# A change to a kernel

A Trainium2 kernel in raw Bass. Each change is traced through the code before it is run; then its result is given, and at the end why.

## The inputs

From the reference program:

~~~python
kernel_name = 'mk_gnn_resnorm_d1_gnn_r8_a3c55a'
~~~

The reference program's inputs, by name, type and shape:

~~~text
x: float32 [12500, 128]
src: int32 [400000]
dst: int32 [400000]
edge_attr_4: float32 [400000, 4]
L0_gnn_agg_W: float32 [128, 128]
L0_gnn_agg_b: float32 [128]
L0_gnn_edge_W1: float32 [4, 128]
L0_gnn_edge_b1: float32 [128]
L0_gnn_edge_W2: float32 [128, 1]
L0_gnn_edge_b2: float32 [1]
L0_gnn_upd_W1: float32 [256, 128]
L0_gnn_upd_b1: float32 [128]
L0_gnn_upd_W2: float32 [128, 128]
L0_gnn_upd_b2: float32 [128]
L0_gnn_ln_g: float32 [128]
L0_gnn_ln_b: float32 [128]
L0_gnn_res_W: float32 [128, 128]
~~~

## The kernel

This version passes the check below. Parts that the changes do not touch are left out, as marked.

~~~python
from contextlib import ExitStack
import concourse.bass as bass
from concourse import mybir
def gnn_layer(nc, x, src, dst, edge_attr, agg_w, agg_b, edge_w1, edge_b1, edge_w2, edge_b2,
              upd_w1, upd_b1, upd_w2, upd_b2, ln_g, ln_b, res_w, out):
    F32 = mybir.dt.float32
    BF16 = mybir.dt.bfloat16
    I32 = mybir.dt.int32
    ALU = mybir.AluOpType
    ACT = mybir.ActivationFunctionType
    AX = mybir.AxisListType
    P = 128
    N, D = x.shape
    E, A = edge_attr.shape
    J = 25
    C = E // (P * J)
    W = -(-N // P)
    TAIL = N - (W - 1) * P
    GW = 4
    G = W // GW
    GL = W - G * GW
    S = 5
    T = J // S
    Q = [0, 1, 2, 0, 1, 0]
    KB = T * len(Q) * A
    BANKS = [[g + T * b for b in range(GW)] for g in range(T)] + [[20, 21, 22, 23], [24]]
    HG = len(BANKS)
    DC = D + 1
    EPS = 1e-5
    assert C * P * J == E and C % 2 == 1 and G % 2 == 0 and GL == 2 and J % S == 0
    assert S == GW + 1 and J == sum(map(len, BANKS)) and KB <= P
    z_dram = nc.dram_tensor("z_nodes", [N, D], F32).ap()
    src_c = src.rearrange("(c p j) -> c p j", p=P, j=J)
    dst_c = dst.rearrange("(c p j) -> c p j", p=P, j=J)
    dst_rows = dst.rearrange("(c e) -> c e", e=P * J)
    attr_c = edge_attr.rearrange("(c p j) a -> c p (j a)", p=P, j=J)
    def group_rows(t, i):
        return t[bass.ds(i * (GW * P), GW * P), :].rearrange("(w p) f -> p w f", p=P)
    ctx = ExitStack()
    with ctx:
        def sb(name, shape, dt=F32):
            return ctx.enter_context(nc.sbuf_tensor(name, shape, dt))
        def sem(name):
            return ctx.enter_context(nc.semaphore(name))
        ident = sb("ident", [P, P])
        ident_b = sb("ident_b", [P, P], BF16)
        iota_i = sb("iota_i", [P, P], I32)
        iota_f = sb("iota_f", [P, P])
        base_i = sb("base_i", [P, W], I32)
        base_f = sb("base_f", [P, W])
# ... lines 51 to 61 left out
        w_e2 = sb("w_e2", [P, 1])
# ... lines 63 to 71 left out
        x_in = [sb(f"x_in{p}", [P, GW, D]) for p in range(2)]
        yT = [sb(f"yT{p}", [P, GW * P]) for p in range(2)]
        z_sb = [sb(f"z_sb{p}", [P, GW, D]) for p in range(2)]
        dst_tab = sb("dst_tab", [C, P * J], I32)
        mm_f = sb("mm_f", [C, 2])
        mm_i = sb("mm_i", [C, 2], I32)
        mm_w = sb("mm_w", [C, 2], I32)
        span_f = sb("span_f", [C, 2])
        span_i = sb("span_i", [1, C, 2], I32)
        src_sb = [sb(f"src_sb{p}", [P, J], I32) for p in range(2)]
        dst_sb = [sb(f"dst_sb{p}", [P, J], I32) for p in range(2)]
        attr_sb = [sb(f"attr_sb{p}", [P, J, A]) for p in range(2)]
        attr_r = [sb(f"attr_r{k}", [P, J, A]) for k in range(2)]
        attr_q = [sb(f"attr_q{p}", [P, J, len(Q), A], BF16) for p in range(2)]
        attrT = sb("attrT", [KB, S * P], BF16)
        e_h = [sb(f"e_h{p}", [P, GW * P]) for p in range(2)]
        tanh_e = sb("tanh_e", [P, J])
        e_w = [sb(f"e_w{p}", [P, J]) for p in range(2)]
        dst_f = sb("dst_f", [P, J])
        dst_loc = sb("dst_loc", [P, J])
        ring = sb("ring", [P, J, D])
        msg = [sb(f"msg{p}", [P, J, DC]) for p in range(2)]
        onehot = sb("onehot", [P, J, P])
        acc = sb("acc", [P, W + 1, DC])
        cnt = sb("cnt", [P, W])
        rcnt = sb("rcnt", [P, W])
        agg_n = [msg[p][:, 0:GW, 0:D] for p in range(2)]
        xb = [msg[p][:, GW:2 * GW, 0:D] for p in range(2)]
        ctr = [msg[p][:, 2 * GW:3 * GW, 0:D] for p in range(2)]
        fin = [msg[p][:, 3 * GW:4 * GW, 0:D] for p in range(2)]
        hT = e_h
        res = z_sb
        stats = [[sb(f"stats{k}{p}", [P, GW, 6]) for p in range(2)] for k in range(2)]
        mv = [[sb(f"mv{k}{p}", [P, GW, 2]) for p in range(2)] for k in range(2)]
# ... lines 106 to 108 left out
        banks = [ctx.enter_context(nc.psum_tensor(f"banks{b}", [P, 1024], F32)) for b in range(4)]
        bank = [banks[b // 2][:, (b % 2) * 512:(b % 2) * 512 + 512] for b in range(8)]
        psXT, psA, psZ = bank[0:2], bank[2:4], bank[4:6]
        psAttr, psEw, psHid, psAgg, psTab = bank[0].bitcast(BF16), bank[1], bank[2:4], banks[2], bank[6]
        psU, psH, psN = bank[0:2], bank[2:4], bank[4:6]
        first_in = sem("first_in")
        w_in = sem("w_in")
# ... lines 116 to 119 left out
        pool_const = sem("pool_const")
# ... lines 121 to 129 left out
        z_ready = sem("z_ready")
        z_out = [sem(f"z_out{p}") for p in range(2)]
        tab_step = sem("tab_step")
        span_f_ready = sem("span_f_ready")
        span_mm = sem("span_mm")
        span_ready = sem("span_ready")
        src_in = [sem(f"src_in{p}") for p in range(2)]
        dst_in = [sem(f"dst_in{p}") for p in range(2)]
        attr_in = [sem(f"attr_in{p}") for p in range(2)]
        attr_step = sem("attr_step")
        attr_ready = sem("attr_ready")
# ... lines 141 to 143 left out
        e_h_ready = sem("e_h_ready")
        ew_mm = sem("ew_mm")
        tanh_ready = sem("tanh_ready")
        e_w_ready = sem("e_w_ready")
        dst_f_ready = sem("dst_f_ready")
        gathered = [sem(f"gathered{s}") for s in range(S)]
        scaled = sem("scaled")
        loc_ready = sem("loc_ready")
        onehot_ready = sem("onehot_ready")
        onehot_used = sem("onehot_used")
        chunk_used = sem("chunk_used")
        acc_added = sem("acc_added")
        rcnt_ready = sem("rcnt_ready")
# ... lines 157 to 173 left out
        FIRST_IN = 16 * 3
        WEIGHTS_IN = 16 * 9
        BEFORE_LAST = 16 * (G // 2)
        LO = G * GW * P
        def small(i, least=2):
            return isinstance(i, int) and i < least
        def over_groups(eng, stages):
            lag = max(k for _, k in stages)
            first = lag + 2 + lag % 2
            for t in range(first):
                for f, k in stages:
                    if t >= k:
                        f(t - k, (t - k) % 2)
            with eng.Fori(first, G - 1, 2) as t:
                for odd in range(2):
                    for f, k in stages:
                        f(t + (odd - k), (odd - k) % 2)
            for t in range(G, G + 1 + lag):
                for f, k in stages:
                    if t - k <= G:
                        f(t - k, (t - k) % 2, *([True] if t - k == G else []))
        block = ctx.enter_context(nc.Block())
        @block.sync
        def _(sp):
            def load_x(i, p, last=False):
                if last:
                    sp.wait_ge(tail_zero, 1)
                    sp.dma_start(x_in[p][:, 0, :], x[LO:LO + P, :]).then_inc(x_ready[p], 16)
                    sp.dma_start(x_in[p][0:TAIL, 1, :], x[LO + P:N, :]).then_inc(x_ready[p], 16)
                    return
                if not small(i):
                    sp.wait_ge(xT_mm, i - 1)
                sp.dma_start(x_in[p][:, :, :], group_rows(x, i)).then_inc(x_ready[p], 16)
            def load_attr(c, p):
                if not small(c):
                    sp.wait_ge(attr_ready, c - 1)
                sp.dma_start(attr_sb[p][:, :, :].rearrange("p j a -> p (j a)"),
                             attr_c[bass.ds(c, 1), :, :].rearrange("o p j -> (o p) j")).then_inc(attr_in[p], 16)
            sp.dma_start(w_agg[:, :], agg_w).then_inc(first_in, 16)
            load_x(0, 0)
            load_x(1, 1)
            load_attr(0, 0)
            load_attr(1, 1)
            for i in range(2, 4):
                load_x(i, i % 2)
            R = C // 8 * 8
            sp.dma_start(dst_tab[0:R, :], dst_rows[0:R, :]).then_inc(tab_in, 16)
            sp.dma_start(dst_tab[R:C, :], dst_rows[R:C, :]).then_inc(tab_in, 16)
            with sp.Fori(4, G - 1, 2) as g:
                load_x(g, 0)
                load_x(g + 1, 1)
            load_x(G, 0, last=True)
            def load_src(c, p):
                if not small(c):
                    sp.wait_ge(scaled, S * (c - 1))
                sp.dma_start(src_sb[p][:, :],
                             src_c[bass.ds(c, 1), :, :].rearrange("o p j -> (o p) j")).then_inc(src_in[p], 16)
            def load_dst(c, p):
                if not small(c):
                    sp.wait_ge(dst_f_ready, c - 1)
                sp.dma_start(dst_sb[p][:, :],
                             dst_c[bass.ds(c, 1), :, :].rearrange("o p j -> (o p) j")).then_inc(dst_in[p], 16)
            for p in range(2):
                load_src(p, p)
                load_dst(p, p)
            load_attr(2, 0)
            load_attr(3, 1)
            with sp.Fori(2, C - 4, 2) as c:
                for p in range(2):
                    load_attr(c + (2 + p), p)
                    load_src(c + p, p)
                    load_dst(c + p, p)
            load_attr(C - 1, 0)
            for c in range(C - 3, C):
                load_src(c, c % 2)
                load_dst(c, c % 2)
            def load_xo(i, p, last=False):
                if not small(i):
                    sp.wait_ge(xb_ready, i - 1)
                if last:
                    sp.dma_start(x_in[p][:, 0, :], x[LO:LO + P, :]).then_inc(xo_in[p], 16)
                    sp.dma_start(x_in[p][0:TAIL, 1, :], x[LO + P:N, :]).then_inc(xo_in[p], 16)
                else:
                    sp.dma_start(x_in[p][:, :, :], group_rows(x, i)).then_inc(xo_in[p], 16)
# ... lines 258 to 269 left out
        def _(pool):
            nc.gpsimd.memset(ident[:, :], 0.0).then_inc(pool_const, 1)
            pool.wait_ge(pool_const, 1)
            nc.gpsimd.affine_select(out=ident[:, :], in_=ident[:, :], compare_op=ALU.not_equal, fill=1.0, base=0,
                                    pattern=[[-1, P]], channel_multiplier=1).then_inc(pool_const, 1)
            nc.gpsimd.iota(iota_i[:, :], [[1, P]], base=0, channel_multiplier=0).then_inc(pool_const, 1)
            nc.gpsimd.iota(base_i[:, :], [[P, W]], base=0, channel_multiplier=0).then_inc(pool_const, 1)
            nc.gpsimd.memset(minus_half[:, :], -0.5).then_inc(pool_const, 1)
            for p in range(2):
                nc.gpsimd.memset(msg[p][:, :, D:DC], 1.0).then_inc(pool_const, 1)
            nc.gpsimd.memset(acc[:, :, :], 0.0).then_inc(pool_const, 1)
            pool.wait_ge(z_out[0], BEFORE_LAST + 32)
            pool.wait_ge(z_out[1], BEFORE_LAST)
            count = pool.alloc_register("segments_read")
            pool.reg_mov(count, 0)
            def gather_chunk(c, p):
                pool.wait_ge(src_in[p], 8 * (c - p) + 16)
                for s in range(S):
                    if not small(c, 1):
                        pool.reg_add(count, count, 1)
                        pool.wait_ge(pool_const, 5)
                        pool.wait_ge(scaled, count)
                    for j in range(s * T, s * T + T):
                        nc.gpsimd.indirect_dma_start(
                            out=ring[:, j, :], out_offset=None, in_=z_dram[:, :],
                            in_offset=bass.IndirectOffsetOnAxis(ap=src_sb[p][:, j:j + 1], axis=0),
                        ).then_inc(gathered[s], 16)
            gather_chunk(0, 0)
            gather_chunk(1, 1)
            with pool.Fori(2, C - 2, 2) as c:
                gather_chunk(c, 0)
                gather_chunk(c + 1, 1)
            gather_chunk(C - 1, 0)
            def shift_x(i, p, last=False):
                nw = GL if last else GW
                pool.wait_ge(xo_in[p], (BEFORE_LAST + 32) if last else 8 * (i - p) + 16)
                if not small(i):
                    pool.wait_ge(r_ready, i - 1)
                nc.gpsimd.tensor_tensor(xb[p][:, 0:nw, :], x_in[p][:, 0:nw, :],
                                        b_row[:, :].unsqueeze(1).to_broadcast([P, nw, D]),
                                        ALU.add).then_inc(xb_ready, 1)
            def inv_std(k):
                def stage(i, p, last=False):
                    nw = GL if last else GW
                    pool.wait_ge(var_ready[k], i + 1)
                    if k == 1 and not small(i):
                        pool.wait_ge(res_ready, i - 1)
                    nc.gpsimd.tensor_tensor(rstd[k][p][:, 0:nw], var_e[k][p][:, 0:nw], minus_half[:, 0:nw],
                                            ALU.pow).then_inc(rstd_ready[k], 1)
                return stage
            pool.wait_ge(rcnt_ready, 2)
            over_groups(pool, [(inv_std(0), 1), (inv_std(1), 2), (shift_x, 0)])
        @block.scalar
        def _(act):
# ... lines 324 to 359 left out
            def edge_step(c, p):
                later = not small(c, 1)
                act.wait_ge(attr_mm, c + 1)
                if later:
                    act.wait_ge(hid_mm, HG * c)
                nc.scalar.copy(attrT[:, :], psAttr[0:KB, 0:S * P]).then_inc(attrT_ready, 1)
                for g in range(HG):
                    n = len(BANKS[g]) * P
                    act.wait_ge(hid_mm, HG * c + g + 1)
                    if g >= 2:
                        act.wait_ge(ew_mm, HG * c + g - 1)
                    elif later:
                        act.wait_ge(ew_mm, HG * c)
                    nc.scalar.activation(e_h[g % 2][:, 0:n], psHid[g % 2][:, 0:n], ACT.Silu,
                                         bias=b_e1[:, :]).then_inc(e_h_ready, 1)
                act.wait_ge(ew_mm, HG * c + HG)
                nc.scalar.activation(tanh_e[:, :], psEw[:, 0:J], ACT.Tanh, bias=b_e2h[:, :],
                                     scale=0.5).then_inc(tanh_ready, 1)
                act.wait_ge(tanh_ready, c + 1)
                nc.scalar.activation(e_w[p][:, :], tanh_e[:, :], ACT.Copy, bias=0.5, scale=0.5).then_inc(e_w_ready, 1)
            def scale_step(c, p):
                act.wait_ge(e_w_ready, c + 1)
                if not small(c):
                    act.wait_ge(chunk_used, c - 1)
                for s in range(S):
                    act.wait_ge(gathered[s], (c + 1) * (16 * T))
                    for j in range(s * T, s * T + T):
                        ins = nc.scalar.activation(msg[p][:, j, 0:D], ring[:, j, :], ACT.Copy,
                                                   scale=e_w[p][:, j:j + 1])
                    ins.then_inc(scaled, 1)
            edge_step(0, 0)
            edge_step(1, 1)
# ... lines 392 to 435 left out
        def _(pe):
# ... lines 437 to 464 left out
            def edge_net(c, p):
                later = not small(c, 1)
                pe.wait_ge(attr_ready, c + 1)
                if later:
                    pe.wait_ge(attrT_ready, c)
                for b in range(S):
                    mm = nc.tensor.transpose(psAttr[0:KB, b * P:b * P + P],
                                             attr_q[p][:, b * T:b * T + T, :, :].rearrange("p t q a -> p (t q a)"),
                                             ident_b[:, :])
                mm.then_inc(attr_mm, 1)
                pe.wait_ge(attrT_ready, c + 1)
                if later:
                    pe.wait_ge(e_h_ready, HG * c)
                def hidden(g):
                    to = psHid[g % 2]
                    if g < T:
                        mm = nc.tensor.matmul(to[:, 0:GW * P], w_e1b[:, g, :], attrT[:, 0:GW * P],
                                              start=True, stop=True)
                    else:
                        for n, j in enumerate(BANKS[g]):
                            mm = nc.tensor.matmul(to[:, n * P:n * P + P], w_e1b[:, j % T, :],
                                                  attrT[:, (j // T) * P:(j // T) * P + P], start=True, stop=True)
                    mm.then_inc(hid_mm, 1)
                hidden(0)
                hidden(1)
                if later:
                    pe.wait_ge(tanh_ready, c)
                for g in range(HG):
                    pe.wait_ge(e_h_ready, HG * c + g + 1)
                    for n, j in enumerate(BANKS[g]):
                        mm = nc.tensor.matmul(psEw[:, j:j + 1], e_h[g % 2][:, n * P:n * P + P],
                                              w_e2[:, :], start=True, stop=True)
                    mm.then_inc(ew_mm, 1)
                    if g + 2 < HG:
                        hidden(g + 2)
            visit = pe.alloc_register("pe_visit")
            pe.reg_mov(visit, 0)
            win = [pe.alloc_register("pe_win_lo"), pe.alloc_register("pe_win_hi")]
            def aggregate(c, p):
                pe.wait_ge(scaled, S * c + S)
                pe.load(win, span_i[0:1, bass.ds(c, 1), :])
                lo = pe.snap(win[0], min_val=0, max_val=W - 1)
                hi = pe.snap(win[1], min_val=1, max_val=W)
                with pe.Fori(lo, hi, 1) as w:
                    v = pe.snap(visit, min_val=0, max_val=W * C)
                    pe.wait_ge(acc_added, v + 1)
                    for s in range(S):
                        pe.wait_ge(onehot_ready, v * S + s + 1)
                        for j in range(s * T, s * T + T):
                            mm = nc.tensor.matmul(psAgg[:, bass.ds((v % 2) * 512, DC)], onehot[:, j, :],
                                                  msg[p][:, j, :], start=(j == 0), stop=(j == J - 1))
                        mm.then_inc(onehot_used, 1)
                    pe.reg_add(visit, visit, 1)
                pe.wait_ge(onehot_used, pe.snap(visit, min_val=0, max_val=W * C) * S + S)
                pe.sem_inc(chunk_used, 1)
            edge_net(0, 0)
            edge_net(1, 1)
            pe.wait_ge(span_f_ready, 2)
            for k in range(2):
                mm = nc.tensor.matmul(psTab[0:1, k * P:k * P + C], span_f[:, k:k + 1], ident[0:C, 0:C],
                                      start=True, stop=True)
            mm.then_inc(span_mm, 1)
            pe.wait_ge(span_ready, 2)
            edge_net(2, 0)
            aggregate(0, 0)
            edge_net(3, 1)
            aggregate(1, 1)
            with pe.Fori(3, C - 3, 2) as c:
                edge_net(c + 1, 0)
                aggregate(c - 1, 0)
                edge_net(c + 2, 1)
                aggregate(c, 1)
            edge_net(C - 1, 0)
            aggregate(C - 3, 0)
            aggregate(C - 2, 1)
            aggregate(C - 1, 0)
            def update1(i, p, last=False):
                nw = GL if last else GW
                pe.wait_ge(agg_ready, i + 1)
                if not small(i):
                    pe.wait_ge(u_ready, i - 1)
                nc.tensor.matmul(psU[p][:, 0:nw * P], w_u1x[:, :], xT[:, bass.ds(i * (GW * P), nw * P)],
                                 start=True, stop=False)
                for w in range(nw):
                    mm = nc.tensor.matmul(psU[p][:, w * P:w * P + P], agg_n[p][:, w, :], ident[:, :],
                                          start=False, stop=(w == nw - 1))
                mm.then_inc(u_mm, 1)
# ... lines 552 to 560 left out
            def transpose_h(i, p, last=False):
                pe.wait_ge(hT_ready, i + 1)
                if not small(i):
                    pe.wait_ge(ctr_ready, i - 1)
                for w in range(GL if last else GW):
                    mm = nc.tensor.transpose(psN[p][:, w * P:w * P + P], hT[p][:, w * P:w * P + P], ident[:, :])
                mm.then_inc(n_mm, 1)
            over_groups(pe, [(update1, 0), (update2, 1), (transpose_h, 2)])
        @block.vector
        def _(dve):
            nc.vector.memset(w_e1b[:, :, :], 0.0).then_inc(w_e1_split, 1)
            dve.wait_ge(w_e1_in, 32)
            nc.vector.tensor_copy(w_e1p[0][:, :], w_e1[:, :]).then_inc(tab_step, 1)
            dve.wait_ge(tab_step, 1)
            nc.vector.tensor_tensor(w_e1r[0][:, :], w_e1[:, :], w_e1p[0][:, :], ALU.subtract).then_inc(w_e1_split, 1)
            dve.wait_ge(w_e1_split, 2)
            nc.vector.tensor_copy(w_e1p[1][:, :], w_e1r[0][:, :]).then_inc(w_e1_split, 1)
# ... lines 578 to 581 left out
            nc.vector.tensor_copy(w_e1p[2][:, :], w_e1r[1][:, :]).then_inc(w_e1_split, 1)
            dve.wait_ge(pool_const, 4)
            nc.vector.tensor_copy(ident_b[:, :], ident[:, :]).then_inc(dve_const, 1)
            nc.vector.tensor_copy(iota_f[:, :], iota_i[:, :]).then_inc(dve_const, 1)
            nc.vector.tensor_copy(base_f[:, :], base_i[:, :]).then_inc(dve_const, 1)
            nc.vector.tensor_scalar(b_e2h[:, :], b_e2[:, :], 0.5, None, ALU.mult).then_inc(dve_const, 1)
            def split_attr(c, p):
                a, q = attr_sb[p], attr_q[p]
                def copies(k):
                    return [P, J, k, A]
                dve.wait_ge(attr_in[p], 8 * (c - p) + 16)
                if not small(c):
                    dve.wait_ge(attr_mm, c - 1)
                nc.vector.tensor_copy(q[:, :, 0:3, :], a[:, :, :].unsqueeze(2).to_broadcast(copies(3))).then_inc(attr_step, 1)
                dve.wait_ge(attr_step, c * 4 + 1)
                nc.vector.tensor_tensor(attr_r[0][:, :, :], a[:, :, :], q[:, :, 0, :], ALU.subtract).then_inc(attr_step, 1)
                dve.wait_ge(attr_step, c * 4 + 2)
                nc.vector.tensor_copy(q[:, :, 3:5, :], attr_r[0][:, :, :].unsqueeze(2).to_broadcast(copies(2))).then_inc(attr_step, 1)
                dve.wait_ge(attr_step, c * 4 + 3)
                nc.vector.tensor_tensor(attr_r[1][:, :, :], attr_r[0][:, :, :], q[:, :, 3, :], ALU.subtract).then_inc(attr_step, 1)
                dve.wait_ge(attr_step, c * 4 + 4)
                nc.vector.tensor_copy(q[:, :, 5, :], attr_r[1][:, :, :]).then_inc(attr_ready, 1)
# ... lines 604 to 616 left out
                nc.vector.tensor_copy(z_sb[p][:, 0:nw, :].rearrange("p w f -> p (w f)"),
                                      psZ[p][:, 0:nw * P]).then_inc(z_ready, 1)
            over_groups(dve, [(evacuate_xT, 0), (evacuate_z, 2)])
            dve.wait_ge(tab_in, 32)
            nc.vector.tensor_reduce(mm_f[:, 0:1], dst_tab[:, :], AX.X, ALU.min).then_inc(tab_step, 1)
            nc.vector.tensor_reduce(mm_f[:, 1:2], dst_tab[:, :], AX.X, ALU.max).then_inc(tab_step, 1)
            dve.wait_ge(tab_step, 3)
            nc.vector.tensor_copy(mm_i[:, :], mm_f[:, :]).then_inc(tab_step, 1)
            dve.wait_ge(tab_step, 4)
            nc.vector.tensor_scalar(mm_w[:, :], mm_i[:, :], P.bit_length() - 1, None,
                                    ALU.arith_shift_right).then_inc(tab_step, 1)
            dve.wait_ge(tab_step, 5)
            nc.vector.tensor_copy(span_f[:, 0:1], mm_w[:, 0:1]).then_inc(span_f_ready, 1)
            nc.vector.tensor_scalar(span_f[:, 1:2], mm_w[:, 1:2], 1, None, ALU.add).then_inc(span_f_ready, 1)
            nc.vector.memset(psAgg[:, 512:512 + DC], 0.0).then_inc(dve_const, 1)
            dve.wait_ge(span_mm, 1)
            for k in range(2):
                nc.vector.tensor_copy(span_i[0:1, :, k], psTab[0:1, k * P:k * P + C]).then_inc(span_ready, 1)
            dve.wait_ge(dve_const, 5)
            dve.wait_ge(pool_const, 8)
            dve.sem_inc(onehot_used, S)
            dve.sem_inc(acc_added, 1)
            visit = dve.alloc_register("dve_visit")
            dve.reg_mov(visit, 0)
            before = dve.alloc_register("dve_window_before")
            dve.reg_mov(before, W)
            win = [dve.alloc_register("dve_win_lo"), dve.alloc_register("dve_win_hi")]
            def add_before(v, own=False):
                window = dve.snap(before, min_val=0, max_val=W)
                to = acc[:, bass.ds(window, 1), :].rearrange("p o f -> p (o f)")
                dve.wait_ge(onehot_used, v * S + S)
                dve.wait_ge(acc_added, v + 1)
                if own:
                    dve.wait_ge(onehot_ready, v * S + S)
                nc.vector.tensor_tensor(to, to, psAgg[:, bass.ds(((v + 1) % 2) * 512, DC)],
                                        ALU.add).then_inc(acc_added, 1)
            def visit_windows(c, p):
                dve.wait_ge(dst_in[p], 8 * (c - p) + 16)
                nc.vector.tensor_copy(dst_f[:, :], dst_sb[p][:, :]).then_inc(dst_f_ready, 1)
                dve.wait_ge(dst_f_ready, c + 1)
                dve.load(win, span_i[0:1, bass.ds(c, 1), :])
                lo = dve.snap(win[0], min_val=0, max_val=W - 1)
                hi = dve.snap(win[1], min_val=1, max_val=W)
                with dve.Fori(lo, hi, 1) as w:
                    v = dve.snap(visit, min_val=0, max_val=W * C)
                    nc.vector.tensor_scalar(dst_loc[:, :], dst_f[:, :], base_f[:, bass.ds(w, 1)], None,
                                            ALU.subtract).then_inc(loc_ready, 1)
                    dve.wait_ge(loc_ready, v + 1)
                    for s in range(S):
                        t = slice(s * T, s * T + T)
                        dve.wait_ge(onehot_used, v * S + s + 1)
                        nc.vector.tensor_tensor(onehot[:, t, :], iota_f[:, :].unsqueeze(1).to_broadcast([P, T, P]),
                                                dst_loc[:, t].unsqueeze(2).to_broadcast([P, T, P]),
                                                ALU.is_equal).then_inc(onehot_ready, 1)
                    add_before(v, own=True)
                    dve.reg_mov(before, w)
                    dve.reg_add(visit, visit, 1)
            split_attr(2, 0)
            split_attr(3, 1)
            dve.wait_ge(span_ready, 2)
            visit_windows(0, 0)
            with dve.Fori(1, C - 5, 2) as c:
                split_attr(c + 3, 0)
                visit_windows(c, 1)
                split_attr(c + 4, 1)
                visit_windows(c + 1, 0)
            split_attr(C - 1, 0)
            for c in range(C - 4, C):
                visit_windows(c, c % 2)
            v = dve.snap(visit, min_val=0, max_val=W * C)
            add_before(v)
            dve.wait_ge(acc_added, v + 2)
            nc.vector.tensor_scalar(cnt[:, :], acc[:, 0:W, D], 1.0, None, ALU.max).then_inc(rcnt_ready, 1)
            dve.wait_ge(rcnt_ready, 1)
            nc.vector.reciprocal(rcnt[:, :], cnt[:, :]).then_inc(rcnt_ready, 1)
            def windows(last):
                return range(GL if last else GW)
# ... lines 694 to 710 left out
            def aggregate_stats(k, p, last):
                for w in windows(last):
                    ins = nc.vector.bn_aggr(mv[k][p][:, w, :], stats[k][p][:, w, :])
                ins.then_inc(mv_ready[k], 1)
# ... lines 715 to 771 left out
_INS = ['x', 'src', 'dst', 'edge_attr_4', 'L0_gnn_agg_W', 'L0_gnn_agg_b', 'L0_gnn_edge_W1', 'L0_gnn_edge_b1',
        'L0_gnn_edge_W2', 'L0_gnn_edge_b2', 'L0_gnn_upd_W1', 'L0_gnn_upd_b1', 'L0_gnn_upd_W2', 'L0_gnn_upd_b2',
        'L0_gnn_ln_g', 'L0_gnn_ln_b', 'L0_gnn_res_W']
def kernel(**inputs):
# ... lines 776 to 781 left out
    for name in _INS:
        a = _np.ascontiguousarray(inputs[name])
        arrays[f"in_{name}_dram"] = a
        args.append(nc.dram_tensor(f"in_{name}_dram", a.shape, _mybir.dt.from_np(a.dtype), kind="ExternalInput").ap())
    shape = _np.shape(inputs["x"])
    args.append(nc.dram_tensor("out_dram", shape, _mybir.dt.float32, kind="ExternalOutput").ap())
# ... lines 788 to 791 left out
~~~

## The check

Each version is built for the chip and then run in the instruction-level simulator with its race detector on. The run must end, and the outputs must be finite and agree with the reference within bounds. A version can fail by a data race, a semaphore race, a deadlock, NaN or inf, wrong values, a read of memory that it has not written, or a refusal by the build. The simulator fills memory that was never written with NaN and refuses most reads of bytes that still belong to an earlier tile.

## Change 1, to the kernel above

~~~diff
--- before.py
+++ after.py
@@ -30,8 +30,8 @@
     assert C * P * J == E and C % 2 == 1 and G % 2 == 0 and GL == 2 and J % S == 0
     assert S == GW + 1 and J == sum(map(len, BANKS)) and KB <= P
     z_dram = nc.dram_tensor("z_nodes", [N, D], F32).ap()
-    src_c = src.rearrange("(c p j) -> c p j", p=P, j=J)
-    dst_c = dst.rearrange("(c p j) -> c p j", p=P, j=J)
+    src_c = src.rearrange("(c j p) -> c j p", p=P, j=J)
+    dst_c = dst.rearrange("(c j p) -> c j p", p=P, j=J)
     dst_rows = dst.rearrange("(c e) -> c e", e=P * J)
     attr_c = edge_attr.rearrange("(c p j) a -> c p (j a)", p=P, j=J)
     def group_rows(t, i):
@@ -72,34 +72,34 @@
         x_in = [sb(f"x_in{p}", [P, GW, D]) for p in range(2)]
         yT = [sb(f"yT{p}", [P, GW * P]) for p in range(2)]
         z_sb = [sb(f"z_sb{p}", [P, GW, D]) for p in range(2)]
-        dst_tab = sb("dst_tab", [C, P * J], I32)
-        mm_f = sb("mm_f", [C, 2])
-        mm_i = sb("mm_i", [C, 2], I32)
-        mm_w = sb("mm_w", [C, 2], I32)
-        span_f = sb("span_f", [C, 2])
-        span_i = sb("span_i", [1, C, 2], I32)
+        mm_f = sb("mm_f", [C, S, 2])
+        mm_i = sb("mm_i", [C, S, 2], I32)
+        mm_w = sb("mm_w", [C, S, 2], I32)
+        span_i = sb("span_i", [1, C, S * 2], I32)
+        idx_rows = [sb(f"idx_rows{p}", [2 * J, P], I32) for p in range(2)]
+        idx_f = sb("idx_f", [P, P])
         src_sb = [sb(f"src_sb{p}", [P, J], I32) for p in range(2)]
-        dst_sb = [sb(f"dst_sb{p}", [P, J], I32) for p in range(2)]
         attr_sb = [sb(f"attr_sb{p}", [P, J, A]) for p in range(2)]
         attr_r = [sb(f"attr_r{k}", [P, J, A]) for k in range(2)]
         attr_q = [sb(f"attr_q{p}", [P, J, len(Q), A], BF16) for p in range(2)]
         attrT = sb("attrT", [KB, S * P], BF16)
-        e_h = [sb(f"e_h{p}", [P, GW * P]) for p in range(2)]
+        e_h = sb("e_h", [P, J * P])
         tanh_e = sb("tanh_e", [P, J])
         e_w = [sb(f"e_w{p}", [P, J]) for p in range(2)]
-        dst_f = sb("dst_f", [P, J])
-        dst_loc = sb("dst_loc", [P, J])
+        dst_f = [sb(f"dst_f{p}", [P, J]) for p in range(2)]
         ring = sb("ring", [P, J, D])
-        msg = [sb(f"msg{p}", [P, J, DC]) for p in range(2)]
+        msg = sb("msg", [P, J, DC])
         onehot = sb("onehot", [P, J, P])
+        dst_tab = onehot.bitcast(I32)[0:C, :, :].rearrange("c j p -> c (j p)")
         acc = sb("acc", [P, W + 1, DC])
         cnt = sb("cnt", [P, W])
         rcnt = sb("rcnt", [P, W])
-        agg_n = [msg[p][:, 0:GW, 0:D] for p in range(2)]
-        xb = [msg[p][:, GW:2 * GW, 0:D] for p in range(2)]
-        ctr = [msg[p][:, 2 * GW:3 * GW, 0:D] for p in range(2)]
-        fin = [msg[p][:, 3 * GW:4 * GW, 0:D] for p in range(2)]
-        hT = e_h
+        free = [msg, ring]
+        agg_n = [free[p][:, 0:GW, 0:D] for p in range(2)]
+        xb = [free[p][:, GW:2 * GW, 0:D] for p in range(2)]
+        ctr = [free[p][:, 2 * GW:3 * GW, 0:D] for p in range(2)]
+        fin = [free[p][:, 3 * GW:4 * GW, 0:D] for p in range(2)]
+        hT = [e_h[:, p * GW * P:(p + 1) * GW * P] for p in range(2)]
         res = z_sb
         stats = [[sb(f"stats{k}{p}", [P, GW, 6]) for p in range(2)] for k in range(2)]
         mv = [[sb(f"mv{k}{p}", [P, GW, 2]) for p in range(2)] for k in range(2)]
@@ -109,7 +109,7 @@
         banks = [ctx.enter_context(nc.psum_tensor(f"banks{b}", [P, 1024], F32)) for b in range(4)]
         bank = [banks[b // 2][:, (b % 2) * 512:(b % 2) * 512 + 512] for b in range(8)]
         psXT, psA, psZ = bank[0:2], bank[2:4], bank[4:6]
-        psAttr, psEw, psHid, psAgg, psTab = bank[0].bitcast(BF16), bank[1], bank[2:4], banks[2], bank[6]
+        psAttr, psEw, psHid, psAgg, psIdx = bank[0].bitcast(BF16), bank[1], bank[2:4], banks[2], bank[6]
         psU, psH, psN = bank[0:2], bank[2:4], bank[4:6]
         first_in = sem("first_in")
         w_in = sem("w_in")
@@ -130,11 +130,14 @@
         z_ready = sem("z_ready")
         z_out = [sem(f"z_out{p}") for p in range(2)]
         tab_step = sem("tab_step")
-        span_f_ready = sem("span_f_ready")
-        span_mm = sem("span_mm")
-        span_ready = sem("span_ready")
-        src_in = [sem(f"src_in{p}") for p in range(2)]
-        dst_in = [sem(f"dst_in{p}") for p in range(2)]
+        windows_ready = sem("windows_ready")
+        span_in = sem("span_in")
+        idx_in = [sem(f"idx_in{p}") for p in range(2)]
+        idx_f_zero = sem("idx_f_zero")
+        idx_f_ready = sem("idx_f_ready")
+        idx_mm = sem("idx_mm")
+        src_ready = sem("src_ready")
+        dst_ready = sem("dst_ready")
         attr_in = [sem(f"attr_in{p}") for p in range(2)]
         attr_step = sem("attr_step")
         attr_ready = sem("attr_ready")
@@ -145,12 +148,10 @@
         ew_mm = sem("ew_mm")
         tanh_ready = sem("tanh_ready")
         e_w_ready = sem("e_w_ready")
-        dst_f_ready = sem("dst_f_ready")
         gathered = [sem(f"gathered{s}") for s in range(S)]
         scaled = sem("scaled")
-        loc_ready = sem("loc_ready")
         onehot_ready = sem("onehot_ready")
-        onehot_used = sem("onehot_used")
+        sums_ready = sem("sums_ready")
         chunk_used = sem("chunk_used")
         acc_added = sem("acc_added")
         rcnt_ready = sem("rcnt_ready")
@@ -209,6 +210,12 @@
                     sp.wait_ge(attr_ready, c - 1)
                 sp.dma_start(attr_sb[p][:, :, :].rearrange("p j a -> p (j a)"),
                              attr_c[bass.ds(c, 1), :, :].rearrange("o p j -> (o p) j")).then_inc(attr_in[p], 16)
+            def load_idx(c, p):
+                if not small(c):
+                    sp.wait_ge(idx_f_ready, c - 1)
+                for k, rows in enumerate((src_c, dst_c)):
+                    sp.dma_start(idx_rows[p][k * J:k * J + J, :],
+                                 rows[bass.ds(c, 1), :, :].rearrange("o j p -> (o j) p")).then_inc(idx_in[p], 16)
             sp.dma_start(w_agg[:, :], agg_w).then_inc(first_in, 16)
             load_x(0, 0)
             load_x(1, 1)
@@ -216,6 +223,8 @@
             load_attr(1, 1)
             for i in range(2, 4):
                 load_x(i, i % 2)
+            load_idx(0, 0)
+            load_idx(1, 1)
             R = C // 8 * 8
             sp.dma_start(dst_tab[0:R, :], dst_rows[0:R, :]).then_inc(tab_in, 16)
             sp.dma_start(dst_tab[R:C, :], dst_rows[R:C, :]).then_inc(tab_in, 16)
@@ -223,30 +232,18 @@
                 load_x(g, 0)
                 load_x(g + 1, 1)
             load_x(G, 0, last=True)
-            def load_src(c, p):
-                if not small(c):
-                    sp.wait_ge(scaled, S * (c - 1))
-                sp.dma_start(src_sb[p][:, :],
-                             src_c[bass.ds(c, 1), :, :].rearrange("o p j -> (o p) j")).then_inc(src_in[p], 16)
-            def load_dst(c, p):
-                if not small(c):
-                    sp.wait_ge(dst_f_ready, c - 1)
-                sp.dma_start(dst_sb[p][:, :],
-                             dst_c[bass.ds(c, 1), :, :].rearrange("o p j -> (o p) j")).then_inc(dst_in[p], 16)
-            for p in range(2):
-                load_src(p, p)
-                load_dst(p, p)
             load_attr(2, 0)
             load_attr(3, 1)
-            with sp.Fori(2, C - 4, 2) as c:
+            load_idx(2, 0)
+            load_idx(3, 1)
+            sp.wait_ge(windows_ready, 2)
+            sp.dma_start(span_i[:, :, :], mm_w[:, :, :].rearrange("c s k -> c (s k)")).then_inc(span_in, 16)
+            with sp.Fori(4, C - 2, 2) as c:
                 for p in range(2):
-                    load_attr(c + (2 + p), p)
-                    load_src(c + p, p)
-                    load_dst(c + p, p)
+                    load_attr(c + p, p)
+                    load_idx(c + p, p)
             load_attr(C - 1, 0)
-            for c in range(C - 3, C):
-                load_src(c, c % 2)
-                load_dst(c, c % 2)
+            load_idx(C - 1, 0)
             def load_xo(i, p, last=False):
                 if not small(i):
                     sp.wait_ge(xb_ready, i - 1)
@@ -275,15 +272,14 @@
             nc.gpsimd.iota(iota_i[:, :], [[1, P]], base=0, channel_multiplier=0).then_inc(pool_const, 1)
             nc.gpsimd.iota(base_i[:, :], [[P, W]], base=0, channel_multiplier=0).then_inc(pool_const, 1)
             nc.gpsimd.memset(minus_half[:, :], -0.5).then_inc(pool_const, 1)
-            for p in range(2):
-                nc.gpsimd.memset(msg[p][:, :, D:DC], 1.0).then_inc(pool_const, 1)
+            nc.gpsimd.memset(msg[:, :, D:DC], 1.0).then_inc(pool_const, 1)
             nc.gpsimd.memset(acc[:, :, :], 0.0).then_inc(pool_const, 1)
             pool.wait_ge(z_out[0], BEFORE_LAST + 32)
             pool.wait_ge(z_out[1], BEFORE_LAST)
             count = pool.alloc_register("segments_read")
             pool.reg_mov(count, 0)
             def gather_chunk(c, p):
-                pool.wait_ge(src_in[p], 8 * (c - p) + 16)
+                pool.wait_ge(src_ready, c + 1)
                 for s in range(S):
                     if not small(c, 1):
                         pool.reg_add(count, count, 1)
@@ -366,25 +362,23 @@
                 for g in range(HG):
                     n = len(BANKS[g]) * P
                     act.wait_ge(hid_mm, HG * c + g + 1)
-                    if g >= 2:
-                        act.wait_ge(ew_mm, HG * c + g - 1)
-                    elif later:
-                        act.wait_ge(ew_mm, HG * c)
-                    nc.scalar.activation(e_h[g % 2][:, 0:n], psHid[g % 2][:, 0:n], ACT.Silu,
+                    first, step = BANKS[g][0], T if g < T else 1
+                    to = e_h[:, :].rearrange("f (p j) -> f j p", j=J)[:, first:BANKS[g][-1] + 1:step, :]
+                    nc.scalar.activation(to, psHid[g % 2][:, 0:n].rearrange("f (j p) -> f j p", p=P), ACT.Silu,
                                          bias=b_e1[:, :]).then_inc(e_h_ready, 1)
-                act.wait_ge(ew_mm, HG * c + HG)
+                act.wait_ge(ew_mm, c + 1)
                 nc.scalar.activation(tanh_e[:, :], psEw[:, 0:J], ACT.Tanh, bias=b_e2h[:, :],
                                      scale=0.5).then_inc(tanh_ready, 1)
                 act.wait_ge(tanh_ready, c + 1)
                 nc.scalar.activation(e_w[p][:, :], tanh_e[:, :], ACT.Copy, bias=0.5, scale=0.5).then_inc(e_w_ready, 1)
             def scale_step(c, p):
                 act.wait_ge(e_w_ready, c + 1)
-                if not small(c):
-                    act.wait_ge(chunk_used, c - 1)
+                if not small(c, 1):
+                    act.wait_ge(chunk_used, c)
                 for s in range(S):
                     act.wait_ge(gathered[s], (c + 1) * (16 * T))
                     for j in range(s * T, s * T + T):
-                        ins = nc.scalar.activation(msg[p][:, j, 0:D], ring[:, j, :], ACT.Copy,
+                        ins = nc.scalar.activation(msg[:, j, 0:D], ring[:, j, :], ACT.Copy,
                                                    scale=e_w[p][:, j:j + 1])
                     ins.then_inc(scaled, 1)
             edge_step(0, 0)
@@ -489,53 +483,53 @@
                 hidden(1)
                 if later:
                     pe.wait_ge(tanh_ready, c)
-                for g in range(HG):
-                    pe.wait_ge(e_h_ready, HG * c + g + 1)
-                    for n, j in enumerate(BANKS[g]):
-                        mm = nc.tensor.matmul(psEw[:, j:j + 1], e_h[g % 2][:, n * P:n * P + P],
-                                              w_e2[:, :], start=True, stop=True)
-                    mm.then_inc(ew_mm, 1)
-                    if g + 2 < HG:
-                        hidden(g + 2)
+                for g in range(2, HG):
+                    pe.wait_ge(e_h_ready, HG * c + g - 1)
+                    hidden(g)
+                pe.wait_ge(e_h_ready, HG * c + HG)
+                for j in range(J):
+                    mm = nc.tensor.matmul(psEw[:, j:j + 1], e_h[:, j * P:j * P + P], w_e2[:, :], start=True, stop=True)
+                mm.then_inc(ew_mm, 1)
+            def transpose_idx(c, p):
+                pe.wait_ge(idx_f_ready, c + 1)
+                if not small(c, 1):
+                    pe.wait_ge(dst_ready, c)
+                nc.tensor.transpose(psIdx[:, 0:P], idx_f[:, :], ident[:, :]).then_inc(idx_mm, 1)
             visit = pe.alloc_register("pe_visit")
             pe.reg_mov(visit, 0)
-            win = [pe.alloc_register("pe_win_lo"), pe.alloc_register("pe_win_hi")]
+            win = [pe.alloc_register(f"pe_win{n}") for n in range(2 * S)]
             def aggregate(c, p):
-                pe.wait_ge(scaled, S * c + S)
                 pe.load(win, span_i[0:1, bass.ds(c, 1), :])
-                lo = pe.snap(win[0], min_val=0, max_val=W - 1)
-                hi = pe.snap(win[1], min_val=1, max_val=W)
-                with pe.Fori(lo, hi, 1) as w:
-                    v = pe.snap(visit, min_val=0, max_val=W * C)
-                    pe.wait_ge(acc_added, v + 1)
-                    for s in range(S):
-                        pe.wait_ge(onehot_ready, v * S + s + 1)
+                for s in range(S):
+                    pe.wait_ge(scaled, S * c + s + 1)
+                    lo = pe.snap(win[2 * s], min_val=0, max_val=W - 1)
+                    hi = pe.snap(win[2 * s + 1], min_val=1, max_val=W)
+                    with pe.Fori(lo, hi, 1):
+                        v = pe.snap(visit, min_val=0, max_val=W * C * S)
+                        pe.wait_ge(acc_added, v + 1)
+                        pe.wait_ge(onehot_ready, v + 1)
                         for j in range(s * T, s * T + T):
                             mm = nc.tensor.matmul(psAgg[:, bass.ds((v % 2) * 512, DC)], onehot[:, j, :],
-                                                  msg[p][:, j, :], start=(j == 0), stop=(j == J - 1))
-                        mm.then_inc(onehot_used, 1)
-                    pe.reg_add(visit, visit, 1)
-                pe.wait_ge(onehot_used, pe.snap(visit, min_val=0, max_val=W * C) * S + S)
+                                                  msg[:, j, :], start=(j == s * T), stop=(j == s * T + T - 1))
+                        mm.then_inc(sums_ready, 1)
+                        pe.reg_add(visit, visit, 1)
+                pe.wait_ge(sums_ready, pe.snap(visit, min_val=0, max_val=W * C * S) + 1)
                 pe.sem_inc(chunk_used, 1)
+            transpose_idx(0, 0)
+            transpose_idx(1, 1)
             edge_net(0, 0)
             edge_net(1, 1)
-            pe.wait_ge(span_f_ready, 2)
-            for k in range(2):
-                mm = nc.tensor.matmul(psTab[0:1, k * P:k * P + C], span_f[:, k:k + 1], ident[0:C, 0:C],
-                                      start=True, stop=True)
-            mm.then_inc(span_mm, 1)
-            pe.wait_ge(span_ready, 2)
-            edge_net(2, 0)
+            pe.wait_ge(span_in, 16)
+            transpose_idx(2, 0)
             aggregate(0, 0)
-            edge_net(3, 1)
-            aggregate(1, 1)
-            with pe.Fori(3, C - 3, 2) as c:
+            with pe.Fori(1, C - 4, 2) as c:
+                transpose_idx(c + 2, 1)
                 edge_net(c + 1, 0)
-                aggregate(c - 1, 0)
+                aggregate(c, 1)
+                transpose_idx(c + 3, 0)
                 edge_net(c + 2, 1)
-                aggregate(c, 1)
+                aggregate(c + 1, 0)
             edge_net(C - 1, 0)
-            aggregate(C - 3, 0)
             aggregate(C - 2, 1)
             aggregate(C - 1, 0)
             def update1(i, p, last=False):
@@ -569,6 +563,7 @@
         @block.vector
         def _(dve):
             nc.vector.memset(w_e1b[:, :, :], 0.0).then_inc(w_e1_split, 1)
+            nc.vector.memset(idx_f[:, :], 0.0).then_inc(idx_f_zero, 1)
             dve.wait_ge(w_e1_in, 32)
             nc.vector.tensor_copy(w_e1p[0][:, :], w_e1[:, :]).then_inc(tab_step, 1)
             dve.wait_ge(tab_step, 1)
@@ -585,6 +580,8 @@
             nc.vector.tensor_copy(iota_f[:, :], iota_i[:, :]).then_inc(dve_const, 1)
             nc.vector.tensor_copy(base_f[:, :], base_i[:, :]).then_inc(dve_const, 1)
             nc.vector.tensor_scalar(b_e2h[:, :], b_e2[:, :], 0.5, None, ALU.mult).then_inc(dve_const, 1)
+            visit = dve.alloc_register("dve_visit")
+            dve.reg_mov(visit, 0)
             def split_attr(c, p):
                 a, q = attr_sb[p], attr_q[p]
                 def copies(k):
@@ -617,73 +614,88 @@
                 nc.vector.tensor_copy(z_sb[p][:, 0:nw, :].rearrange("p w f -> p (w f)"),
                                       psZ[p][:, 0:nw * P]).then_inc(z_ready, 1)
             over_groups(dve, [(evacuate_xT, 0), (evacuate_z, 2)])
+            def convert_idx(c, p):
+                dve.wait_ge(idx_in[p], 16 * (c - p) + 32)
+                if not small(c, 1):
+                    dve.wait_ge(idx_mm, c)
+                nc.vector.tensor_copy(idx_f[0:2 * J, :], idx_rows[p][:, :]).then_inc(idx_f_ready, 1)
+            def take_idx(c, p):
+                dve.wait_ge(idx_mm, c + 1)
+                if not small(c):
+                    dve.wait_ge(scaled, S * (c - 1))
+                nc.vector.tensor_copy(src_sb[p][:, :], psIdx[:, 0:J]).then_inc(src_ready, 1)
+                if not small(c):
+                    dve.wait_ge(onehot_ready, dve.snap(visit, min_val=0, max_val=W * C * S))
+                nc.vector.tensor_copy(dst_f[p][:, :], psIdx[:, J:2 * J]).then_inc(dst_ready, 1)
+            dve.wait_ge(idx_f_zero, 1)
+            convert_idx(0, 0)
+            take_idx(0, 0)
+            convert_idx(1, 1)
+            take_idx(1, 1)
+            convert_idx(2, 0)
             dve.wait_ge(tab_in, 32)
-            nc.vector.tensor_reduce(mm_f[:, 0:1], dst_tab[:, :], AX.X, ALU.min).then_inc(tab_step, 1)
-            nc.vector.tensor_reduce(mm_f[:, 1:2], dst_tab[:, :], AX.X, ALU.max).then_inc(tab_step, 1)
+            segments = dst_tab.rearrange("c (s e) -> c s e", s=S)
+            nc.vector.tensor_reduce(mm_f[:, :, 0], segments, AX.X, ALU.min).then_inc(tab_step, 1)
+            nc.vector.tensor_reduce(mm_f[:, :, 1], segments, AX.X, ALU.max).then_inc(tab_step, 1)
             dve.wait_ge(tab_step, 3)
-            nc.vector.tensor_copy(mm_i[:, :], mm_f[:, :]).then_inc(tab_step, 1)
+            nc.vector.tensor_copy(mm_i[:, :, :], mm_f[:, :, :]).then_inc(tab_step, 1)
             dve.wait_ge(tab_step, 4)
-            nc.vector.tensor_scalar(mm_w[:, :], mm_i[:, :], P.bit_length() - 1, None,
-                                    ALU.arith_shift_right).then_inc(tab_step, 1)
-            dve.wait_ge(tab_step, 5)
-            nc.vector.tensor_copy(span_f[:, 0:1], mm_w[:, 0:1]).then_inc(span_f_ready, 1)
-            nc.vector.tensor_scalar(span_f[:, 1:2], mm_w[:, 1:2], 1, None, ALU.add).then_inc(span_f_ready, 1)
+            nc.vector.tensor_scalar(mm_w[:, :, :], mm_i[:, :, :], P.bit_length() - 1, None,
+                                    ALU.arith_shift_right).then_inc(windows_ready, 1)
+            dve.wait_ge(windows_ready, 1)
+            nc.vector.tensor_scalar(mm_w[:, :, 1], mm_w[:, :, 1], 1, None, ALU.add).then_inc(windows_ready, 1)
             nc.vector.memset(psAgg[:, 512:512 + DC], 0.0).then_inc(dve_const, 1)
-            dve.wait_ge(span_mm, 1)
-            for k in range(2):
-                nc.vector.tensor_copy(span_i[0:1, :, k], psTab[0:1, k * P:k * P + C]).then_inc(span_ready, 1)
             dve.wait_ge(dve_const, 5)
-            dve.wait_ge(pool_const, 8)
-            dve.sem_inc(onehot_used, S)
+            dve.wait_ge(pool_const, 7)
+            dve.sem_inc(sums_ready, 1)
             dve.sem_inc(acc_added, 1)
-            visit = dve.alloc_register("dve_visit")
-            dve.reg_mov(visit, 0)
             before = dve.alloc_register("dve_window_before")
             dve.reg_mov(before, W)
-            win = [dve.alloc_register("dve_win_lo"), dve.alloc_register("dve_win_hi")]
-            def add_before(v, own=False):
+            win = [dve.alloc_register(f"dve_win{n}") for n in range(2 * S)]
+            seg_free = [dve.alloc_register(f"dve_segment_free{s}") for s in range(S)]
+            for s in range(S):
+                dve.reg_mov(seg_free[s], 1)
+            def add_before(v):
                 window = dve.snap(before, min_val=0, max_val=W)
                 to = acc[:, bass.ds(window, 1), :].rearrange("p o f -> p (o f)")
-                dve.wait_ge(onehot_used, v * S + S)
+                dve.wait_ge(sums_ready, v + 1)
                 dve.wait_ge(acc_added, v + 1)
-                if own:
-                    dve.wait_ge(onehot_ready, v * S + S)
                 nc.vector.tensor_tensor(to, to, psAgg[:, bass.ds(((v + 1) % 2) * 512, DC)],
                                         ALU.add).then_inc(acc_added, 1)
             def visit_windows(c, p):
-                dve.wait_ge(dst_in[p], 8 * (c - p) + 16)
-                nc.vector.tensor_copy(dst_f[:, :], dst_sb[p][:, :]).then_inc(dst_f_ready, 1)
-                dve.wait_ge(dst_f_ready, c + 1)
                 dve.load(win, span_i[0:1, bass.ds(c, 1), :])
-                lo = dve.snap(win[0], min_val=0, max_val=W - 1)
-                hi = dve.snap(win[1], min_val=1, max_val=W)
-                with dve.Fori(lo, hi, 1) as w:
-                    v = dve.snap(visit, min_val=0, max_val=W * C)
-                    nc.vector.tensor_scalar(dst_loc[:, :], dst_f[:, :], base_f[:, bass.ds(w, 1)], None,
-                                            ALU.subtract).then_inc(loc_ready, 1)
-                    dve.wait_ge(loc_ready, v + 1)
-                    for s in range(S):
-                        t = slice(s * T, s * T + T)
-                        dve.wait_ge(onehot_used, v * S + s + 1)
-                        nc.vector.tensor_tensor(onehot[:, t, :], iota_f[:, :].unsqueeze(1).to_broadcast([P, T, P]),
-                                                dst_loc[:, t].unsqueeze(2).to_broadcast([P, T, P]),
-                                                ALU.is_equal).then_inc(onehot_ready, 1)
-                    add_before(v, own=True)
-                    dve.reg_mov(before, w)
-                    dve.reg_add(visit, visit, 1)
+                dve.wait_ge(dst_ready, c + 1)
+                for s in range(S):
+                    lo = dve.snap(win[2 * s], min_val=0, max_val=W - 1)
+                    hi = dve.snap(win[2 * s + 1], min_val=1, max_val=W)
+                    t = slice(s * T, s * T + T)
+                    with dve.Fori(lo, hi, 1) as w:
+                        v = dve.snap(visit, min_val=0, max_val=W * C * S)
+                        dve.wait_ge(sums_ready, dve.snap(seg_free[s], min_val=1, max_val=W * C * S + 1))
+                        nc.vector.scalar_tensor_tensor(
+                            onehot[:, t, :], iota_f[:, :].unsqueeze(1).to_broadcast([P, T, P]),
+                            base_f[:, bass.ds(w, 1)], dst_f[p][:, t].unsqueeze(2).to_broadcast([P, T, P]),
+                            ALU.add, ALU.is_equal).then_inc(onehot_ready, 1)
+                        add_before(v)
+                        dve.reg_mov(before, w)
+                        dve.reg_add(visit, visit, 1)
+                        dve.reg_add(seg_free[s], visit, 1)
             split_attr(2, 0)
-            split_attr(3, 1)
-            dve.wait_ge(span_ready, 2)
+            dve.wait_ge(span_in, 16)
             visit_windows(0, 0)
-            with dve.Fori(1, C - 5, 2) as c:
+            with dve.Fori(1, C - 4, 2) as c:
+                take_idx(c + 1, 0)
+                convert_idx(c + 2, 1)
+                split_attr(c + 2, 1)
+                visit_windows(c, 1)
+                take_idx(c + 2, 1)
+                convert_idx(c + 3, 0)
                 split_attr(c + 3, 0)
-                visit_windows(c, 1)
-                split_attr(c + 4, 1)
                 visit_windows(c + 1, 0)
-            split_attr(C - 1, 0)
-            for c in range(C - 4, C):
-                visit_windows(c, c % 2)
-            v = dve.snap(visit, min_val=0, max_val=W * C)
+            take_idx(C - 1, 0)
+            visit_windows(C - 2, 1)
+            visit_windows(C - 1, 0)
+            v = dve.snap(visit, min_val=0, max_val=W * C * S)
             add_before(v)
             dve.wait_ge(acc_added, v + 2)
             nc.vector.tensor_scalar(cnt[:, :], acc[:, 0:W, D], 1.0, None, ALU.max).then_inc(rcnt_ready, 1)
~~~

### Trace

1. The hunks, in order.
 - Views: `src_c`, `dst_c` become "(c j p)"; `attr_c` keeps "(c p j)".
 - Buffers: `mm_f`, `mm_i`, `mm_w` become [C, S, 2]; `span_i` becomes [1, C, 10]; `idx_rows`, `idx_f` are new; `e_h` is one [P, J*P]; `msg` is single; `dst_f` is doubled; `dst_tab` lies over `onehot`; `agg_n`, `xb`, `ctr`, `fin` use `msg` and `ring`; `hT` slices `e_h`.
 - PSUM: bank 6 becomes `psIdx`.
 - Semaphores: `windows_ready`, `span_in`, `idx_*`, `src_ready`, `dst_ready`, `sums_ready` replace the span, src, dst, loc and `onehot_used` ones.
 - SP: `load_idx`, the span DMA, loop `Fori(4, C - 2, 2)`.
 - Pool: one `msg` memset, wait on `src_ready`.
 - ACT: permuted `e_h` write, `ew_mm` per chunk, `chunk_used >= c`.
 - PE: `transpose_idx`, aggregation per segment, loop `Fori(1, C - 4, 2)`.
 - DVE: `convert_idx`, `take_idx`, per-segment windows, one fused one-hot, loop `Fori(1, C - 4, 2)`.

2. Do the edge orders agree? An index row j, column p holds edge j*128+p, and the transpose puts it at [p, j]. Attributes put edge p*25+j at [p, j], and ACT writes slot j, lane p of `e_h` at p*25+j. PE then reads `e_h[:, j * P:j * P + P]`, which is edges j*128 to j*128+127. `BANKS[0]` = [0, 5, 10, 15] gives slice 0:16:5, four slots; `BANKS[5]` gives 20:24:1; `BANKS[6]` gives 24:25. The orders match, and `dst_tab.rearrange("c (s e) -> c s e")` cuts the same contiguous segments of 640.

3. May ACT overwrite `e_h` while chunk c-1 is still read? `act.wait_ge(ew_mm, c + 1)` in the preceding `edge_step` has already waited for all 25 products of that chunk. `psHid[g % 2]` is refilled after `e_h_ready >= HG * c + g - 1`, hence after activation g-2. Both reuses are ordered.

4. Index pipeline, first trips. `load_idx(0)` raises `idx_in[0]` to 32, which `16 * (c - p) + 32` expects; chunk 2 expects 64. Full counts are waited for, as the Trainium skill's page "DMA: Bandwidth & Descriptors" demands, and chunk 2's load waits for `idx_f_ready >= 1`. `convert_idx(0)` follows `idx_f_zero`, so rows 50 to 127 of `idx_f` are zeros and not unwritten. PE transposes, `idx_mm` = 1, and DVE copies to `src_sb` and `dst_f`. `transpose_idx(1)` waits for `dst_ready >= 1`. Bank 6 has no other printed user. `src_sb[p]` is rewritten after `scaled >= S * (c - 1)`, when the gathers of c-2 have landed.

5. Window counts. Is the one-hot slot or the PSUM half reused early? DVE seeds `sums_ready` and `acc_added` with 1. Visit v on PE waits `acc_added >= v + 1`, so the sums of v-2 have left bank half v%2; `add_before(v)` waits `sums_ready >= v + 1`, so the sums of v-1 exist. After visit v, `seg_free[s]` = v+2, which is reached when the matmuls of visit v end. The counts hold. `pool_const` now totals 7, and DVE waits for 7.

6. Span table. `tab_step` runs 1, 3, 4; `windows_ready` runs 1, 2 with the in-place add waiting for 1. The SP queue reaches its wait for 2 after `load_idx(3)`, which needs `idx_f_ready >= 2` from `convert_idx(1)`; DVE does that before the reduces. No cycle is closed here. PE and DVE both wait for `span_in >= 16` before loading `span_i`. `onehot` is first written after that, so `dst_tab` has been consumed.

7. Is the end of `Fori` exclusive? The window loop is `Fori(lo, hi, 1)` with hi = (max >> 7) + 1, snapped up to W, and it indexes `base_f[:, bass.ds(w, 1)]` of width W. The end is therefore exclusive.

8. Trips of the new PE and DVE loops. `C % 2 == 1` is asserted, so C-4 is odd. From 1 by 2, the values are 1, 3, ..., C-6. First trip, c = 1: PE transposes 3 and 4, runs `edge_net` 2 and 3, aggregates 1 and 2; DVE takes 2 and 3, converts 3 and 4, splits 3 and 4, visits 1 and 2. These match. Last trip, c = C-6: PE transposes C-4 and C-3, runs `edge_net` C-5 and C-4, aggregates C-6 and C-5; DVE takes C-5 and C-4, converts and splits C-4 and C-3, visits C-6 and C-5.

9. Does the tail pick up from there? DVE goes on with `take_idx(C - 1, 0)`, `visit_windows(C - 2, 1)`, `visit_windows(C - 1, 0)`. PE goes on with `edge_net(C - 1, 0)`, `aggregate(C - 2, 1)`, `aggregate(C - 1, 0)`. Chunks C-4 and C-3 are never visited or aggregated, and `edge_net` is never run for C-3 and C-2. The tail would fit a loop whose last trip is c = C-4, one trip more than the printed bound gives.

10. What the missing trip does to the counters. Transposes ran for chunks 0 to C-3, so `idx_mm` stops at C-2. `take_idx(C - 1, 0)` begins with `dve.wait_ge(idx_mm, c + 1)`, a wait for C. Conversions also stop at C-2, and no further `transpose_idx` stands after the loop. DVE waits for ever.

11. Could PE rescue it? `edge_net(C - 1, 0)` begins with `pe.wait_ge(attr_ready, c + 1)`, a wait for C. `split_attr` ran for 0 to C-3 (0 and 1 taken to be in the left-out lines, with 2 before the loop), so `attr_ready` is C-2. PE blocks there too, and each tail wait is fed only by queues that are already past their loops or blocked.

12. Remaining places. The ACT schedule after `edge_step(1, 1)` is left out, so its order of scale and edge steps is not judged. The Trainium skill does not say whether the span DMA may pair [1, C, 10] with [C, 10], nor whether a tensor handle takes `bitcast`; no fault is drawn from either. The one-hot instruction has two SBUF tensor inputs starting at partition 0, hence one quadrant.

13. Weighing. The layouts, counts and buffer reuse traced above hold in the steady state. The loop bound `C - 4` on both PE and DVE drops one trip, and on every schedule DVE then waits for `idx_mm` = C with C-2 available, while PE waits for `attr_ready` = C. No printed race is met before that. The forecast is a hang at the tail of the edge phase.

Verdict before the run: it deadlocks (chance of passing: 4 in 100).

### Result

The version deadlocked.

~~~text
DeadlockException: Deadlock detected!
simulate(): machine quiescent with 5 timeline(s) still parked — deadlock:
  The program has branches, so an instruction said to be still to come may never run.
  Core 0: DVE is stuck at I-3885 (EventSemaphore, just before kernel.py:626): idx_mm (Sem127) is 123 and must be >= 125. Everything found on this core that adds to it has run; PE I-2164 (Matmult, kernel.py:497) is the last in program order.
  Core 0: PE is stuck at I-2418 (EventSemaphore, just before kernel.py:465): attr_ready (Sem133) is 123 and must be >= 125. Everything found on this core that adds to it has run; DVE I-3648 (TensorCopy, kernel.py:600) is the last in program order.
  Core 0: PL is stuck at I-421 (RegisterAlu, just before kernel.py:289): src_ready (Sem128) is 122 and must be >= 123. DVE I-3886 (TensorCopy, kernel.py:626) would add 1, but comes 1 instruction after I-3885, where DVE is stuck.
  Core 0: ACT is stuck at I-1070 (RegisterAlu, just before kernel.py:361): attr_mm (Sem134) is 122 and must be >= 123. PE I-2423 (Matmult, kernel.py:465) would add 1, but comes 5 instructions after I-2418, where PE is stuck.
  Core 0: SP is stuck at I-155 (DMACopy, kernel.py:254): xb_ready (Sem153) is 0 and must be >= 1. PL I-699 (TensorTensor, kernel.py:304) would add 1, but comes 184 instructions after I-421, where PL is stuck; 6 more instructions would add to it.
~~~

## Trying a fix

Steps 8 to 11 found this fault. With C = 125, `idx_mm` and `attr_ready` stop at C-2 = 123 while DVE and PE wait for 125, because both `Fori(1, C - 4, 2)` loops drop the trip c = C-4. A bound of `C - 2` on both engines gives that trip back.

~~~diff
--- before.py
+++ after.py
@@ -523,5 +523,5 @@
             transpose_idx(2, 0)
             aggregate(0, 0)
-            with pe.Fori(1, C - 4, 2) as c:
+            with pe.Fori(1, C - 2, 2) as c:
                 transpose_idx(c + 2, 1)
                 edge_net(c + 1, 0)
@@ -684,5 +684,5 @@
             dve.wait_ge(span_in, 16)
             visit_windows(0, 0)
-            with dve.Fori(1, C - 4, 2) as c:
+            with dve.Fori(1, C - 2, 2) as c:
                 take_idx(c + 1, 0)
                 convert_idx(c + 2, 1)
~~~

The last trip becomes c = 123 - 2 = 121: it transposes, converts and splits 123 and 124, takes 122 and 123, and aggregates 121 and 122, so the tails join exactly. SP already loads every chunk. The steady state ran to chunk 120 without a reported race. The remaining risk is the node phase, where `msg`, `ring` and `e_h` are reused partly in left-out lines, which a hang could have hidden. A pass is likely. Chance of passing: 88 in 100.

The patched version passed the check.

The pass confirms that the patch cures the hang; a chip was not used. Each loop gains its dropped trip, so all chunks go through transpose, edge network, windows and aggregation. The patch adds no wait and gives up nothing of the change. The two edits were tested together, not singly. The node-phase risk named in the forecast, which rested partly on left-out lines, did not show.

## Why change 1 failed

The rule comes from the code: the last trip of a peeled loop must hand over to its tail. Both tails now begin at chunk C-2, so the last `c` has to be C-4. Before the change DVE's `Fori(1, C - 5, 2)` ended at C-6 and its tail visited four chunks from C-4; PE's `Fori(3, C - 3, 2)` ended at C-4, with a tail from C-3. A chip would hang as well: no instruction still able to run raises the missing counts.

The trace in hindsight. The forecast of a deadlock was right, and steps 8 to 10 decided it, with step 11 for PE. Step 11 rested on left-out lines for the splits of chunks 0 and 1; the printed `attr_ready` of 123 bears that out. Step 12 left open the span DMA's shapes and the `bitcast` of `onehot`; build and simulator took both, and the patched version keeps them. The unprinted ACT schedule played no part: the message has ACT waiting on PE.

To carry over. When a software-pipelined loop is rewritten with different peeled chunks, compute the last trip from the exclusive end and the step, and check that on every engine the tail takes up each stage at the chunk after the last one which that stage handled, and that each tail wait's count is reached by increments that do not themselves depend on that wait.
